# A change to a kernel

A Trainium2 kernel in raw Bass for eight cores. Each change is traced through the code before it is run; then its result is given, and at the end why.

## The inputs

From the reference program:

~~~python
kernel_name = 'mk_xattn_ffn_d4_seqx_r8_79cab8'
~~~

The reference program's inputs, by name, type and shape, before any split over the cores:

~~~text
x: float32 [2, 512, 128]
ctx_1024: float32 [2, 77, 128]
mask_Bx1x1xS2_ik0: int32 [2, 1, 1, 77]
mask_1x1xSxS2_fk0: float32 [1, 1, 512, 77]
mask_Bx1xS2_ik1: int32 [2, 1, 77]
L0_xattn_fc_w: float32 [128, 128]
L0_xattn_fc_b: float32 [128]
L0_ffn_W1: float32 [512, 128]
L0_ffn_b1: float32 [512]
L0_ffn_W2: float32 [128, 512]
L0_ffn_b2: float32 [128]
L1_xattn_Wq: float32 [128, 1024]
L1_xattn_bq: float32 [1024]
L1_xattn_Wk: float32 [128, 1024]
L1_xattn_bk: float32 [1024]
L1_xattn_Wv: float32 [128, 1024]
L1_xattn_bv: float32 [1024]
L1_xattn_Wo: float32 [1024, 128]
L1_xattn_bo: float32 [128]
L1_ffn_gate_w: float32 [512, 128]
L1_ffn_up_w: float32 [512, 128]
L1_ffn_down_w: float32 [128, 512]
L1_ffn_s_in: float32 [1]
L1_ffn_s_in_down: float32 [1]
L2_xattn_Wq: float32 [128, 128]
L2_xattn_bq: float32 [128]
L2_xattn_Wk: float32 [128, 128]
L2_xattn_bk: float32 [128]
L2_xattn_Wv: float32 [128, 128]
L2_xattn_bv: float32 [128]
L2_xattn_Wp: float32 [128, 128]
L2_xattn_bp: float32 [128]
L2_ffn_ln1_w: float32 [4, 128]
L2_ffn_ln2_w: float32 [4, 128]
L2_ffn_wq: float32 [4, 128, 1024]
L2_ffn_wk: float32 [4, 128, 256]
L2_ffn_wv: float32 [4, 128, 256]
L2_ffn_wo: float32 [4, 1024, 128]
L2_ffn_wr: float32 [4, 128, 8]
L2_ffn_wg: float32 [4, 8, 128, 256]
L2_ffn_wu: float32 [4, 8, 128, 256]
L2_ffn_wd: float32 [4, 8, 256, 128]
L3_ffn_gate_w: float32 [8, 128]
L3_ffn_w1: float32 [8, 512, 128]
L3_ffn_w2: float32 [8, 128, 512]
L3_ffn_w3: float32 [8, 512, 128]
~~~

## The kernel

This version passes the check below. Parts that the changes do not touch are left out, as marked.

~~~python
from contextlib import ExitStack
import numpy as np
import concourse.bass as bass
from concourse import mybir
F32 = mybir.dt.float32
BF16 = mybir.dt.bfloat16
F32R = mybir.dt.float32r
U32 = mybir.dt.uint32
I32 = mybir.dt.int32
ALU = mybir.AluOpType
ACT = mybir.ActivationFunctionType
AX = mybir.AxisListType
P = 128
NCORES = 8
NB, SEQ = 2, 512
QUARTERS = NCORES // NB
NT = SEQ // P
HALVES = 2
TPH = NT // HALVES
HS = TPH * P
# ... lines 21 to 28 left out
L = 4
LAST = L - 1
NG = 4
HD = 64
NE = 8
# ... lines 34 to 40 left out
HPG = NH // NG
VC = HD + 1
ROT = 4
# ... lines 44 to 51 left out
OWN_HALF = HALVES
KEYS, PAIR0, PAIR1, VALUES = range(4)
# ... lines 54 to 61 left out
def half_cols(h):
    return slice(half_tiles(h)[0] * P, (half_tiles(h)[-1] + 1) * P)
# ... lines 64 to 68 left out
def query_cols(l, qt):
    return slice(0, P) if l == LAST else slice(qt * P, (qt + 1) * P)
# ... lines 71 to 76 left out
def projections(l, h):
    if l < LAST:
        return (KEYS, PAIR0, PAIR1, VALUES)
    return (PAIR0, PAIR1) if h == OWN_HALF else (KEYS, VALUES)
def transformer_steps():
    steps = []
    def at(slot, part, *key):
        steps.append((slot, part, key))
    def normed(slot, l, w, h):
        at(slot, "square", l, w, h)
        at(slot + 0, "rsqrt", l, w, h)
# ... lines 88 to 94 stand in the diff
                at(slot, "project", l, first_of_pair(g), h, j)
                at(slot + 0.85, "values_out", l, first_of_pair(g), h)
            return
        at(slot, "project", l, g, h, j)
        at(slot + 0.37, "rotate", l, g, h, j)
        at(slot + 0.55, "rope", l, g, h, j)
        at(slot + 1.22, "high", l, g, h, j)
        at(slot + 1.82, "low", l, g, h, j)
    def project_group(slot, step, l, g, h):
        for n, j in enumerate(projections(l, h)):
            project(slot + step * n, l, g, h, j)
# ... lines 106 to 123 left out
    def route(slot, l, h):
        at(slot, "route", l, h)
        at(slot + 0.82, "top", l, h)
        at(slot + 0.93, "top_exp", l, h)
        at(slot + 1.22, "blend", l, h)
    def output(slot, l, h):
        at(slot, "wo", l, h)
        at(slot + 1.46, "add_attn", l, h)
# ... lines 132 to 281 left out
    for l in range(LAST):
# ... lines 283 to 285 left out
        route(end + 4.33, l, 0)
# ... lines 287 to 299 left out
        after = (-7.5, -2.92, 1.16, 8.83) if l > 0 else (-8, -2.1, 5.24, 8.86)
# ... lines 301 to 307 left out
        route(start + 6.13, l, 1)
# ... lines 309 to 311 left out
    normed(start + 1.75, LAST, 0, OWN_HALF)
    ready = []
    for g in range(NG):
        project_group(start + 2.54 + 1.57 * g, 2.65, LAST, g, 1)
        ready.append(project_group(start + 3.33 + 2.66 * g, 0.4, LAST, g, OWN_HALF) + 0.45)
    end = attend(start + 9.44, layer_sweeps(LAST), ready)
    output(end + 0.51, LAST, OWN_HALF)
    route(end + 11.82, LAST, OWN_HALF)
    return [(part, key) for _, part, key in sorted(steps, key=lambda s: s[0])]
STEPS = transformer_steps()
GROUP = {"query_weights_high": "splits_high", "weights4_high": "splits_high", "context_high": "splits_high",
# ... lines 323 to 325 left out
         "absolute_sums": "weights_dve", "mean_scale": "weights_dve", "absolute_max3": "weights_dve",
         "matrix_max3": "weights_dve", "scales3": "weights_dve",
# ... lines 328 to 331 left out
for part, key in STEPS:
    group = GROUP.get(part, part)
    counts[group] = NUMBER[part, key] = counts.get(group, 0) + 1
BY_NUMBER = {(part, n): key for (part, key), n in NUMBER.items()}
READER = {"ln_features": "x_low", "maxima": "maxima_out", "context_turn": "context_features", "stage_out": "add",
# ... lines 337 to 343 stand in the diff
SPARE_USERS = [(part, key) for part, key in STEPS if part in READER and part not in IN_WIDE]
WIDE_USERS = [(part, key) for part, key in STEPS if part in IN_WIDE]
TURN = {step: n for users in (SPARE_USERS, WIDE_USERS) for n, step in enumerate(users)}
assert [key for part, key in STEPS if part == "rows"] == [(i, pair) for i in range(len(SWEEPS)) for pair in range(2)]
def reader_of(part, key):
    return ("values_out", key[0:3]) if part == "project" and key[3] == VALUES else (READER[part], key)
def number(part, *key):
    return NUMBER[part, key]
def last_projection(l, g):
    return max([number("project", l, g, 1, j) for j in (KEYS, PAIR0, PAIR1)] +
               [number("project", l, first_of_pair(g), 1, VALUES)])
def rope_slot(*key):
    return (number("rotate", *key) - 1) % ROT
def spare_bank(part, *key):
    return (4, 7)[TURN[part, key] % 2]
# ... lines 359 to 375 left out
def transformer_program(nc, a, out):
    with ExitStack() as ctx:
# ... lines 378 to 383 left out
        bank = [psum[:, i, :] for i in range(8)]
# ... lines 385 to 388 left out
        xnT = sb("xnT", [P, (NT + 1) * P])
        x_high, x_low = (sb(f"x_{part}", [P, (NT + 1) * P], F32R) for part in ("high", "low"))
        own_cols = slice(OWN * P, (OWN + 1) * P)
# ... lines 392 to 408 left out
        ln_w = sb("ln_w", [P, 2, L])
# ... lines 410 to 426 left out
        top = sb("top", [P, NT, NE])
# ... lines 428 to 467 left out
        def value_scales3(i, cols, by_block=False):
# ... lines 469 to 527 left out
        aw_high, aw_low = (sb(f"aw_{part}", [P, AW_SLOTS, AW_SPLIT], F32R) for part in ("high", "low"))
        rope = sb("rope", [P, 4, SEQ])
        rope_own = sb("rope_own", [P, 2, P])
        rot_c, rot_s = (sb(f"rot_{part}", [P, ROT, HS]) for part in ("cos", "sin"))
        q_parts = sb("q_parts", [P, NG, HPG, HS], F32R)
        k_high, k_low = (sb(f"k_{part}", [P, NG, SEQ], F32R) for part in ("high", "low"))
# ... lines 534 to 540 left out
        with ExitStack() as parts:
            w_high, w_low = (parts.enter_context(nc.sbuf_tensor(f"w_{part}", [P, NE, 2 * FF2], F32R)) for part in ("high", "low"))
# ... lines 543 to 554 left out
        splits_high, splits_low, prepared, prepared_out, weights_dve = (
            sem(n) for n in ("splits_high", "splits_low", "prepared", "prepared_out", "weights_dve"))
# ... lines 557 to 577 left out
        squared, sq_ready, rms_rstd, rms_xn, rms_tp, rms_xT, xh_ready, xl_ready = (
            sem(n) for n in ("squared", "squares_ready", "rms_rstd", "rms_xn", "rms_tp", "rms_xT", "x_high", "x_low"))
        awh_ready, awl_ready, wh_ready, wl_ready = (sem(n) for n in ("aw_high", "aw_low", "w_high", "w_low"))
        projected, rotated, rope_done, high_ready, low_ready, v_ready = (
            sem(n) for n in ("projected", "rotated", "rope_done", "high_ready", "low_ready", "values_ready"))
        rows_full, max_done, shift_ready, block_full, block_exp, block_used = (
            sem(n) for n in ("rows_full", "max_done", "shift_ready", "block_full", "block_exp", "block_used"))
        sums_inv, out_normed, out_turned, oT2_ready, ao_full, attn_added, attn_clipped = (
            sem(n) for n in ("sums_inverted", "out_normed", "out_turned", "outT_ready", "attn_out_full", "attn_added", "attn_clipped"))
        lg_full, lg_read, top_gap, top_exp = (sem(n) for n in ("logits_full", "logits_read", "top_gap", "top_exp"))
# ... lines 588 to 592 left out
        SCORES3, TURNED3, OUT3, LOGITS3 = 1, 2, 3, 4
        SHIFTED3, NORMED3, READ3, GAP3 = 1, 2, 3, 4
        EXP3, COPIED3, MIXED3 = 1, 2, 3
        stored = sem("stored")
# ... lines 597 to 603 stand in the diff
            def __init__(self, eng, s):
                self.eng, self.s, self.n = eng, s, 0
            def __call__(self, ins):
# ... lines 607 to 611 left out
        def tok(n):
            return slice(n * P, (n + 1) * P)
# ... lines 614 to 621 left out
        def rotary(t, slot, l, h, j):
            return t[:, slot, 0:P if h == OWN_HALF else HS]
        def angles(h, j, part):
            if h == OWN_HALF:
                return rope_own[:, part, :]
            return rope[:, 2 * (j == KEYS) + part, half_cols(h)]
        block = ctx.enter_context(nc.Block())
        @block.sync
        def _(sp):
# ... lines 631 to 653 left out
            sp.dma_start(ln_w[:, :, :], a["ln_w"]).then_inc(ld_3, 16)
# ... lines 655 to 676 left out
            for l in range(L):
                if l > 0:
                    sp.wait_ge(ao_full, number("wo", l - 1, 1))
                sp.dma_start(wo_sb[:, :, :], a["wo"][l]).then_inc(ld_wo, 16)
# ... lines 681 to 696 left out
        def _(pool):
# ... lines 698 to 733 left out
            def ln_rsqrt(s, h):
                cols = slice(TPH * h, TPH * (h + 1))
                pool.wait_ge(ln_stats, number("ln_stats", s, h))
                link(pool.tensor_scalar(var_eps[:, cols], mean_var[:, cols, 1], EPS, None, ALU.add))
                pool.tensor_tensor(rstd[:, cols], var_eps[:, cols], half_power[:, :], ALU.pow).then_inc(ln_rstd, 1)
            def ternary_weights(m):
                ROUND = 1.5 * 2.0 ** 23
                w = (w1T[:, :], w2T[:, :, :].rearrange("p c n -> p (c n)"))[m]
                pool.wait_ge(weights_dve, number("mean_scale"))
                link(pool.tensor_scalar(w, w, wrec[:, m:m + 1], ROUND, ALU.mult, ALU.add))
                link(pool.tensor_scalar(w, w, ROUND, 1.0, ALU.subtract, ALU.min))
                pool.tensor_scalar(w1_ternary[:, :] if m == 0 else w, w, -1.0, None, ALU.max).then_inc(ternary_done, 1)
            def scale_weights3(m):
                w = nvw[:, m, :].rearrange("p (n b) -> p n b", b=BLOCK)
                pool.wait_ge(weights_dve, number("scales3"))
                link(pool.tensor_tensor(w, w, block_scales3(3, m), ALU.mult))
                pool.tensor_scalar(w, w, 6.0, -6.0, ALU.min, ALU.max).then_inc(w3_scaled, 1)
            def round_levels(to, values, round_by, scales):
                link(pool.tensor_tensor(values, values, round_by, ALU.add))
                link(pool.tensor_tensor(values, values, round_by, ALU.subtract))
# ... lines 754 to 757 left out
            def round_hidden3(t):
                pool.wait_ge(binades, number("binades_hidden3", t))
                if t >= TPH:
# ... lines 761 to 766 stand in the diff
                elif part == "constants":
                    later_constants()
                elif part == "keys_low":
# ... lines 770 to 784 left out
                elif part == "rsqrt":
                    tiles = half_tiles(key[2])
                    cols = slice(tiles[0], tiles[-1] + 1)
                    pool.wait_ge(sq_ready, number("square", *key))
                    pool.tensor_tensor(rstd[:, cols], var_eps[:, cols], half_power[:, 0:len(tiles)], ALU.pow).then_inc(rms_rstd, 1)
                elif part == "rope":
                    l, g, h, j = key
                    slot = rope_slot(*key)
                    to_c, to_s, angle = rotary(rot_c, slot, l, h, j), rotary(rot_s, slot, l, h, j), angles(h, j, 1)
                    pool.wait_ge(rotated, number("rotate", *key))
                    link(pool.tensor_tensor(to_s, to_s, angle, ALU.mult))
                    pool.tensor_tensor(to_c, to_c, to_s, ALU.add).then_inc(rope_done, 1)
                elif part == "shift":
# ... lines 798 to 800 left out
                    pool.wait_ge(*last_done)
                    for n in range(2):
                        mine = slice(HD * n, HD * (n + 1))
                        cols = slice(query_cols_in_half(l, qt).start + HD * n, query_cols_in_half(l, qt).start + HD * (n + 1))
                        ins = pool.tensor_tensor(q_shift[HD:P, g, :, cols],
                                                 ident[mine, mine].unsqueeze(1).broadcast_to([HD, HPG, HD]),
                                                 negmax[mine, i % 3, :].unsqueeze(2).broadcast_to([HD, HPG, HD]), ALU.mult)
                        if n == 0:
# ... lines 809 to 814 stand in the diff
                pool.wait_ge(ln_stats, k)
                link(pool.tensor_scalar(var_eps[:, OWN:OWN + 1], mean_var[:, OWN:OWN + 1, 1], EPS, None, ALU.add))
                pool.tensor_tensor(rstd[:, OWN:OWN + 1], var_eps[:, OWN:OWN + 1], half_power[:, 0:1], ALU.pow)\
                    .then_inc(ln_rstd, 1)
        @block.tensor
        def _(pe):
# ... lines 821 to 825 left out
            def take_spare(part, key, n):
                wait_read(SPARE_USERS, part, key)
                return bank[spare_bank(part, *key)][:, 0:n]
# ... lines 829 to 831 left out
            def three_passes(to, w, cols):
                pe.matmul(to, w[0], x_high[:, cols], start=True, stop=False)
                pe.matmul(to, w[1], x_high[:, cols], start=False, stop=False)
                return pe.matmul(to, w[0], x_low[:, cols], start=False, stop=True)
# ... lines 836 to 852 left out
            def context_rows(s, t):
                n = number("context_rows", s, t)
                pe.wait_ge(early_low, number("x_low", s, t // TPH))
# ... lines 856 to 864 left out
                for b, (h0, nh) in enumerate(((0, HPB), (HPB, HPB), (2 * HPB, NH - 2 * HPB))):
                    pe.matmul(bank[b][:, 0:nh * SC], x_high[:, tok(t)], kB_high[:, h0 * SC:(h0 + nh) * SC], start=True, stop=False)
# ... lines 867 to 935 left out
            def ternary_up(h, pair):
                to = take_spare("ternary_up", (h, pair), 2 * HS)
                pe.wait_ge(early_low, number("x_low", 1, h))
# ... lines 939 to 954 left out
            def query2(h, c):
                to = take_spare("query2", (h, c), 2 * HS)
                pe.wait_ge(early_low, number("x_low", 2, h))
# ... lines 958 to 1023 left out
            def query4(h):
                to = take_spare("query4", (h,), HS)
                pe.wait_ge(early_low, number("x_low", 4, h))
                pe.wait_ge(splits_low, number("weights4_low"))
                three_passes(to, (l2wq_high[:, :], l2wq_low[:, :]), half_cols(h)).then_inc(q4_full, 1)
            def features(l, w, h):
                to = take_spare("features", (l, w, h), len(half_tiles(h)) * P)
                pe.wait_ge(rms_xn, number("scale", l, w, h))
                for i, t in enumerate(half_tiles(h)):
                    mm = pe.transpose(to[:, tok(i)], xn[:, t, :], ident[:, :])
                mm.then_inc(rms_tp, 1)
            def project(l, g, h, j):
                tiles = half_tiles(h)
# ... lines 1037 to 1042 stand in the diff
                        mm = pe.matmul(to[:, tok(i)], xnT[:, tok(t)], aw[:, g:g + 2, AW_V:AW_V + HD], start=True, stop=True)
                else:
                    pe.wait_ge(awl_ready, number("aw_low", l, g))
                    o = AW_K if j == KEYS else (j - 1) * P
                    mm = three_passes(to, (aw_high[:, g, o:o + P], aw_low[:, g, o:o + P]), half_cols(h))
                mm.then_inc(projected, 1)
            def rows(i, pair):
                l, g, qt = SWEEPS[i]
                n = sweep_keys(i)
                if l == LAST:
                    pe.wait_ge(low_ready, number("low", l, g, 1, KEYS))
                    pe.wait_ge(low_ready, number("low", l, g, OWN_HALF, PAIR1))
                else:
                    pe.wait_ge(low_ready, number("low", l, g, qt // TPH, PAIR1))
# ... lines 1057 to 1065 left out
                for e in range(2):
                    to = bank[pair][:, e * n:(e + 1) * n] if pair_in_bank(i) else bank[e][:, 0:n]
                    pe.matmul(to, q_parts[:, g, 2 * pair + e, query_cols_in_half(l, qt)], k_high[:, g, 0:n],
# ... lines 1069 to 1079 left out
            def score_block(b):
# ... lines 1081 to 1083 left out
                q = q_parts[:, g, :, query_cols_in_half(l, qt)]
# ... lines 1085 to 1090 left out
                pe.matmul(to, k_high[:, g, tok(kb)], q, start=True, stop=False)
# ... lines 1092 to 1096 left out
                pe.matmul(to, k_low[:, g, tok(kb)], q_shift[:, g, :, query_cols_in_half(l, qt)],
                          start=False, stop=True).then_inc(block_full, 1)
            def block_values(b):
# ... lines 1100 to 1103 left out
                pe.wait_ge(v_ready, number("values_out", l, first_of_pair(g), kb // TPH))
# ... lines 1105 to 1121 left out
            def output_projection(l, h):
                tiles = half_tiles(h)
                to = take_spare("wo", (l, h), len(tiles) * P)
                pe.wait_ge(ld_wo, l * 16 + 16)
                pe.wait_ge(oT2_ready, number("out", [i for i in layer_sweeps(l) if SWEEPS[i][2] in tiles][-1]))
                for i, t in enumerate(tiles):
                    for j in range(8):
                        mm = pe.matmul(to[:, tok(i)], oT2[:, j, query_cols(l, t)], wo_sb[:, j, :], start=(j == 0), stop=(j == 7))
# ... lines 1130 to 1136 stand in the diff
                mm.then_inc(lg_full, 1)
            def expert_up(l, h, e):
                n = expert_number(l, h, e)
                pe.wait_ge(wl_ready, number("w_low", l, e))
                pe.wait_ge(xl_ready, number("tokens_low", l, 1, h))
# ... lines 1142 to 1147 left out
                for up in range(2):
                    for c in range(2):
                        cc = slice(up * FF2 + c * P, up * FF2 + (c + 1) * P)
                        mm = three_passes(bank[gate_bank(n) + up][:, c * HS:(c + 1) * HS],
                                          (w_high[:, e, cc], w_low[:, e, cc]), half_cols(h))
# ... lines 1153 to 1166 left out
            def own_experts(base, chunks, weights, loaded):
# ... lines 1168 to 1177 left out
                for k in range(base, base + NE):
# ... lines 1179 to 1182 left out
                    for up in range(2):
                        for c in range(chunks):
                            mm = pe.matmul(bank[2 * up + k % 2][:, tok(c)], w[:, (up * chunks + c) * P:(up * chunks + c + 1) * P],
                                           xnT[:, own_cols], start=True, stop=True)
# ... lines 1187 to 1191 left out
            for part, key in STEPS:
# ... lines 1193 to 1208 left out
                elif part == "mean":
                    to = take_spare("mean", (), 2)
                    pe.wait_ge(consts_pool, 3)
                    pe.wait_ge(weights_dve, number("absolute_sums"))
                    pe.matmul(to, ones[:, :], wsum[:, :], start=True, stop=True).then_inc(mean_full, 1)
                elif part == "turn_max3":
                    to = take_spare("turn_max3", (), P)
                    pe.wait_ge(weights_dve, number("absolute_max3"))
                    pe.transpose(to[0:3, :], wmax[:, :], ident[:, :]).then_inc(max3_full, 1)
                elif part == "spread_max3":
                    to = take_spare("spread_max3", (), 3)
                    pe.wait_ge(weights_dve, number("matrix_max3"))
# ... lines 1221 to 1277 left out
            pe.matmul(bank[0][:, 0:SC], xnT[:, own_cols], ctxT[:, :], start=True, stop=True).then_inc(products3, 1)
# ... lines 1279 to 1284 left out
            pe.matmul(bank[7][:, 0:NE], xnT[:, own_cols], router3[:, :], start=True, stop=True).then_inc(products3, 1)
# ... lines 1286 to 1289 left out
        def _(act):
            def early_high_part(s, h):
                b = spare_bank("ln_features", s, h)
                act.wait_ge(features_full, number("ln_features", s, h))
                nc.scalar.copy(x_high[:, half_cols(h)], bank[b][:, 0:HS]).then_inc(early_high, 1)
            def context_probs(s, h, pair):
                b = wide_bank("context_scores", s, h, pair)
                act.wait_ge(ctx_full, number("context_scores", s, h, pair))
                nc.scalar.activation(probsT[:, h, 2 * pair:2 * pair + 2, :], bank[b].rearrange("p (c n) -> p c n", c=2),
                                     ACT.Exp, scale=(float(P) if s == 0 else 8.0) ** -0.5).then_inc(ctx_exp, 1)
            def relu(h, pair):
                b = spare_bank("ternary_up", h, pair)
# ... lines 1302 to 1307 left out
            def query2_out(h, c):
                b = spare_bank("query2", h, c)
                act.wait_ge(q2_full, number("query2", h, c))
                act.wait_ge(prepared_out, number("values_of2_out", 1))
                for i, j in enumerate((2 * c, 2 * c + 1)):
                    ins = nc.scalar.activation(q2[:, j, half_cols(h)], bank[b][:, i * HS:(i + 1) * HS], ACT.Identity,
                                               bias=l1bqk[:, 0, j:j + 1])
                ins.then_inc(q2_out, 1)
            def turn2_out(t, r):
# ... lines 1317 to 1320 left out
                nc.scalar.copy(probs2T[:, 4 * r:4 * r + 4, tok(t % TPH)],
                               bank[b][0:SC, :].rearrange("p (i n) -> p i n", i=4)).then_inc(t2_out, 1)
            def values2_out(h, j):
                b = spare_bank("values2", h, j)
# ... lines 1325 to 1328 left out
                nc.scalar.copy(out2[:, j, :], bank[b][:, 0:HS]).then_inc(v2_out, 1)
            def silu3(t):
# ... lines 1331 to 1334 left out
                nc.scalar.activation(sgate[:, t % TPH, :], bank[b], ACT.Silu, scale=alpha[:, 0:1]).then_inc(silu3_done, 1)
            def turn3_out(t):
                b = spare_bank("turn3", t)
                act.wait_ge(hqT_full, number("turn3", t))
                if t >= TPH:
                    act.wait_ge(out_full, number("stage_out", 3, t // TPH - 1))
                nc.scalar.copy(hqT_bf[:, t % TPH, :], bank[b].bitcast(BF16)[:, 0:512]).then_inc(hqT_ready, 1)
            def tokens_out(l, w, h):
# ... lines 1343 to 1352 stand in the diff
                    act.wait_ge(x_updated, number("add", 2, 1))
                else:
                    act.wait_ge(projected, last_projection(l - 1, g))
                nc.scalar.copy(aw_high[:, g, :], aw[:, g, 0:AW_SPLIT]).then_inc(awh_ready, 1)
            def expert_weights_high(l, e):
# ... lines 1358 to 1360 left out
                nc.scalar.copy(w_high[:, e, :], stream[:, e, 0:2 * FF2]).then_inc(wh_ready, 1)
            def values_out(l, g, h):
                act.wait_ge(projected, number("project", l, g, h, VALUES))
                if h == 0 and l > 0:
                    act.wait_ge(block_used, FIRST_BLOCK[SWEEPS.index((l - 1, g + 1, TPH)) + 1])
                nc.scalar.copy(v_ones[:, g:g + 2, TPH * h:TPH * (h + 1), 0:HD].rearrange("p g t d -> p t g d"),
                               bank[spare_bank("project", l, g, h, VALUES)][:, 0:HS].rearrange("p (t g d) -> p t g d", t=TPH, g=2))\
                    .then_inc(v_ready, 1)
            def high_part(l, g, h, j):
                slot = rope_slot(l, g, h, j)
# ... lines 1371 to 1373 left out
                if j == KEYS:
                    ins = nc.scalar.copy(k_high[:, g, half_cols(h)], rot_c[:, slot, :])
                else:
                    cols = slice(0, P if h == OWN_HALF else HS)
                    if h == 1:
                        act.wait_ge(block_full, number("block", FIRST_BLOCK[SWEEPS.index((l, g, 0)) + 1] - 1))
                    for e in range(2):
                        mine = slice(64 * e, 64 * e + 64)
                        head = rotary(rot_c, slot, l, h, j)[mine]
                        nc.scalar.copy(q_shift[0:HD, g, 2 * (j - 1) + e, cols], head)
                        ins = nc.scalar.copy(q_parts[mine, g, 2 * (j - 1) + e, cols], head)
                ins.then_inc(high_ready, 1)
# ... lines 1386 to 1390 left out
            def out_features(i):
                l, g, qt = SWEEPS[i]
                act.wait_ge(out_turned, number("turn", i))
                nc.scalar.copy(oT2[:, 2 * g:2 * g + 2, query_cols(l, qt)],
# ... lines 1395 to 1402 left out
            nc.scalar.copy(bias_w[0:SC, 0:HK].rearrange("p (h k) -> p h k", h=NH),
                           ident[0:SC, 0:SC].unsqueeze(1).broadcast_to([SC, NH, SC]))
            nc.scalar.copy(bias_w[MAX_ROW:BIAS_ROWS, 0:HK].rearrange("p (h k) -> p h k", h=NH),
                           ident[MAX_ROW:BIAS_ROWS, MAX_ROW:BIAS_ROWS].unsqueeze(2).broadcast_to([NH, NH, SC])).then_inc(consts_act, 1)
            for part, key in STEPS:
                if part == "context_high":
# ... lines 1409 to 1414 left out
                    nc.scalar.copy(kc_high[:, :], (ctxT if s == 0 else kv_small)[:, :]).then_inc(splits_high, 1)
                elif part == "x_high":
                    early_high_part(*key)
                elif part == "maxima_out":
                    s, h = key
                    act.wait_ge(maxima_full, number("maxima", s, h))
                    nc.scalar.copy(bias_m[MAX_ROW:BIAS_ROWS, s // 4, half_cols(h)],
                                   bank[spare_bank("maxima", s, h)][MAX_ROW:BIAS_ROWS, 0:HS]).then_inc(maxima_out, 1)
                elif part == "context_probs":
                    context_probs(*key)
                elif part == "context_features":
                    s, h = key
                    act.wait_ge(ctx_turned, number("context_turn", s, h))
                    nc.scalar.copy(ctx_oT[:, h, :], bank[spare_bank("context_turn", s, h)][:, 0:HS]).then_inc(ctx_oT_ready, 1)
                elif part == "relu":
                    relu(*key)
                elif part == "query_weights_high":
                    act.wait_ge(ld_1, 80)
                    nc.scalar.copy(l1wq_high[:, :], l1wq).then_inc(splits_high, 1)
                elif part == "query2_out":
                    query2_out(*key)
                elif part == "probs2":
                    t = key[0]
                    act.wait_ge(s2_shifted, number("shift2", t))
                    nc.scalar.activation(probs2[:, t % 3, :], probs2[:, t % 3, :], ACT.Exp, scale=0.125).then_inc(s2_exp, 1)
# ... lines 1440 to 1443 left out
                elif part == "weights3_out":
                    m = key[0]
                    act.wait_ge(wT_full, m + 1)
                    nc.scalar.copy(wT_bf[:, m, :], bank[wide_bank("weights3", m)].bitcast(BF16)[:, 0:512]).then_inc(wT_ready, 1)
                elif part == "input3_out":
                    h = key[0]
                    act.wait_ge(xqT_full, number("input3", h))
                    nc.scalar.copy(xqT_bf[:, h, :], bank[spare_bank("input3", h)].bitcast(BF16)[:, 0:HS]).then_inc(xqT_ready, 1)
# ... lines 1452 to 1455 left out
                elif part == "weights4_high":
                    act.wait_ge(ld_2, 80)
                    nc.scalar.copy(l2wq_high[:, :], l2w[:, 0, :]).then_inc(splits_high, 1)
                elif part == "query4_high":
                    h = key[0]
                    act.wait_ge(q4_full, number("query4", h))
                    nc.scalar.activation(x_high[:, half_cols(h)], bank[spare_bank("query4", h)][:, 0:HS], ACT.Identity,
# ... lines 1463 to 1468 stand in the diff
                    expert_weights_high(*key)
                elif part == "values_out":
                    values_out(*key)
                elif part == "high":
# ... lines 1473 to 1477 left out
                elif part == "top_exp":
                    nt = len(half_tiles(key[1]))
                    act.wait_ge(top_gap, number("top", *key))
# ... lines 1481 to 1488 left out
            def own_features_out(k):
                act.wait_ge(own_tp, k)
                nc.scalar.copy(xnT[:, own_cols], bank[7][:, 0:P]).then_inc(own_xT, 1)
# ... lines 1492 to 1495 left out
            nc.scalar.copy(probs3T[:, :], bank[3][0:SC, 0:P]).then_inc(probs_exp3, 1)
# ... lines 1497 to 1501 left out
        def _(dve):
# ... lines 1503 to 1514 left out
            def layer_norm(s, h):
                dve.wait_ge(ln_rstd, number("ln_rsqrt", s, h))
                dve.wait_ge(ln_stats, number("ln_stats", s, h))
                for t in half_tiles(h):
                    ins = nc.vector.tensor_scalar((y if s == 5 else xn)[:, t, :], x[:, t, :], mean_var[:, t, 0:1], rstd[:, t:t + 1],
                                                  ALU.subtract, ALU.mult)
                ins.then_inc(xn_ready, 1)
            def early_low_part(s, h):
                b = spare_bank("ln_features", s, h)
                dve.wait_ge(early_high, number("x_high", s, h))
                nc.vector.tensor_tensor(x_low[:, half_cols(h)], bank[b][:, 0:HS], x_high[:, half_cols(h)].bitcast(F32),
                                        ALU.subtract).then_inc(early_low, 1)
            def context_low(s):
# ... lines 1528 to 1530 left out
                nc.vector.tensor_tensor(kc_low[:, :], (ctxT if s == 0 else kv_small)[:, :], kc_high[:, :].bitcast(F32),
                                        ALU.subtract).then_inc(splits_low, 1)
# ... lines 1533 to 1588 left out
            def shift2(t):
# ... lines 1590 to 1601 left out
                nc.vector.tensor_tensor(pr[:, 2 * HPB:NH, :], three_banks(1),
                                        m[:, 2 * HPB:NH].unsqueeze(2).broadcast_to([P, NH - 2 * HPB, SC]),
                                        ALU.subtract).then_inc(s2_shifted, 1)
# ... lines 1605 to 1626 left out
            def quantise(to, src, g, cols):
# ... lines 1628 to 1631 left out
                nc.vector.tensor_tensor(blocks_of(to), values, value_scales3(1, cols), ALU.mult).then_inc(quantised, 1)
            def absolute_max3():
# ... lines 1634 to 1636 left out
                nc.vector.tensor_reduce(wmax[:, :], block_scales3(0), AX.X, ALU.max).then_inc(weights_dve, 1)
            def matrix_max3():
                dve.wait_ge(max3_full, 1)
                link(nc.vector.tensor_reduce(gmax[:, :], bank[spare_bank("turn_max3")][0:3, 0:P], AX.X, ALU.max))
                nc.vector.tensor_copy(gmax_rows[:, :], gmax[:, :].broadcast_to([3, P])).then_inc(weights_dve, 1)
            def scales3():
# ... lines 1643 to 1660 left out
                nc.vector.tensor_scalar(rq, rq, 1.0 + 2.0 ** -22, None, ALU.mult).then_inc(weights_dve, 1)
                dve.wait_ge(weights_dve, number("scales3"))
# ... lines 1663 to 1695 left out
            def rms_square(l, w, h):
                tiles = half_tiles(h)
                cols = slice(tiles[0], tiles[-1] + 1)
# ... lines 1699 to 1705 left out
                nc.vector.tensor_scalar(var_eps[:, cols], sq_sum[:, cols], 1.0 / P, EPS, ALU.mult,
# ... lines 1707 to 1715 left out
            def add_attention(l, h):
                b = spare_bank("wo", l, h)
                part = own_or_half(y, h)
                dve.wait_ge(ao_full, number("wo", l, h))
                nc.vector.tensor_tensor(part.rearrange("p t d -> p (t d)"), part.rearrange("p t d -> p (t d)"),
                                        bank[b][:, 0:P * len(half_tiles(h))], ALU.add).then_inc(attn_added, 1)
                dve.wait_ge(attn_added, number("add_attn", l, h))
                nc.vector.tensor_scalar(part, part, 100.0, -100.0, ALU.min, ALU.max).then_inc(attn_clipped, 1)
                dve.wait_ge(attn_clipped, number("add_attn", l, h))
# ... lines 1725 to 1737 left out
            def top_two(nt, b, read_sem, reads, gap_sem=None):
# ... lines 1739 to 1741 left out
                for t in range(nt):
                    ins = nc.vector.max(top[:, t, :], logits[:, t, :])
                link(ins)
                gap = nc.vector.tensor_tensor(rt[:, 0, 0:nt], top[:, 0:nt, 1], top[:, 0:nt, 0], ALU.subtract)
                if gap_sem is not None:
                    gap.then_inc(gap_sem, 1)
                for t in range(nt):
                    ins = nc.vector.max_index(top_i[:, t, :], top[:, t, :], logits[:, t, :])
# ... lines 1750 to 1753 left out
                link(nc.vector.tensor_tensor(hot[:, 3, 0:nt, :], hot[:, 3, 0:nt, :], w2.unsqueeze(2).broadcast_to([P, nt, NE]), ALU.mult))
                link(nc.vector.tensor_tensor(to.rearrange("p e t -> p t e"), hot[:, 2, 0:nt, :],
                                             hot[:, 3, 0:nt, :], ALU.add))
# ... lines 1757 to 1764 stand in the diff
                                        ALU.subtract).then_inc(awl_ready, 1)
            def expert_weights_low(l, e):
                dve.wait_ge(wh_ready, number("w_high", l, e))
                nc.vector.tensor_tensor(w_low[:, e, :], stream[:, e, 0:2 * FF2],
                                        w_high[:, e, :].bitcast(F32), ALU.subtract).then_inc(wl_ready, 1)
            PARTNER = [(i + 16) % 32 for i in range(32)]
            def rotate(l, g, h, j):
                slot, m = rope_slot(l, g, h, j), number("rotate", l, g, h, j)
                to_c, to_s, angle = rotary(rot_c, slot, l, h, j), rotary(rot_s, slot, l, h, j), angles(h, j, 0)
                b = spare_bank("project", l, g, h, j)
                n = angle.shape[-1]
                dve.wait_ge(projected, number("project", l, g, h, j))
                if m == 1:
                    dve.wait_ge(ld_rope, 48)
                if m > ROT:
# ... lines 1780 to 1799 stand in the diff
                if pair_in_bank(i):
                    scores = bank[pair][:, 0:2 * n].rearrange("p (e n) -> p e n", e=2)
                dve.wait_ge(rows_full, number("rows", i, pair))
                if i >= 3:
# ... lines 1804 to 1806 left out
            def normalise(i):
                out_sums = bank[5 + i % 2][:, 0:HPG * VC].rearrange("p (h d) -> p h d", h=HPG)
                dve.wait_ge(block_used, FIRST_BLOCK[i + 1])
                nc.vector.reciprocal(sum_rec[:, i % 2, :], out_sums[:, :, HD]).then_inc(sums_inv, 1)
# ... lines 1811 to 1813 left out
                nc.vector.tensor_tensor(attn_out[:, i % 2, :].rearrange("p (h d) -> p h d", h=HPG), out_sums[:, :, 0:HD],
                                        sum_rec[:, i % 2, :].unsqueeze(2).broadcast_to([P, HPG, HD]), ALU.mult).then_inc(out_normed, 1)
            def choose(l, h):
                nt = len(half_tiles(h))
                dve.wait_ge(lg_full, number("route", l, h))
                top_two(nt, spare_bank("route", l, h), lg_read, number("top", l, h), top_gap)
                one_hot(2, 0, nt)
                link(one_hot(3, 1, nt))
            def choice_weights(l, h):
                nt = len(half_tiles(h))
                to = comb_own[:, :, :] if h == OWN_HALF else comb[:, h, :, :]
# ... lines 1825 to 1865 left out
            for part, key in STEPS:
# ... lines 1867 to 1893 left out
                elif part == "absolute_sums":
                    dve.wait_ge(ld_f, 48)
                    nc.vector.tensor_reduce(wsum[:, 0:1], w1T[:, :], AX.X, ALU.add, apply_absolute_value=True)
                    nc.vector.tensor_reduce(wsum[:, 1:2], w2T[:, :, :], AX.XY, ALU.add, apply_absolute_value=True).then_inc(weights_dve, 1)
                elif part == "mean_scale":
# ... lines 1899 to 1901 left out
                    nc.vector.reciprocal(wrec[:, :], wrec[:, :]).then_inc(weights_dve, 1)
                elif part == "query_weights_low":
                    dve.wait_ge(splits_high, number("query_weights_high"))
                    nc.vector.tensor_tensor(l1wq_low[:, :], l1wq, l1wq_high[:, :].bitcast(F32), ALU.subtract).then_inc(splits_low, 1)
                elif part == "keys2_out":
                    keys2_placed(*key)
                elif part == "values_of2_out":
                    n = key[0]
                    cols = slice(n * 512, (n + 1) * 512)
                    dve.wait_ge(prepared, number("values_of2", n))
                    nc.vector.tensor_tensor(v2[:, cols], bank[wide_bank("values_of2", n)][0:SC, :], l1bv[:, cols], ALU.add).then_inc(prepared_out, 1)
# ... lines 1913 to 1918 left out
                elif part == "matrix_max3":
                    matrix_max3()
                elif part == "scales3":
                    scales3()
# ... lines 1923 to 1932 left out
                elif part == "weights4_low":
                    dve.wait_ge(splits_high, number("weights4_high"))
                    nc.vector.tensor_tensor(l2wq_low[:, :], l2w[:, 0, :], l2wq_high[:, :].bitcast(F32), ALU.subtract).then_inc(splits_low, 1)
                elif part == "keys_values4_out":
                    keys_values4_out(*key)
                elif part == "query4_low":
                    h = key[0]
                    dve.wait_ge(q4_high, number("query4_high", h))
                    nc.vector.scalar_tensor_tensor(x_low[:, half_cols(h)], bank[spare_bank("query4", h)][:, 0:HS], l2bqk[:, 0:1],
                                                   x_high[:, half_cols(h)].bitcast(F32), ALU.add, ALU.subtract).then_inc(q4_low, 1)
                elif part == "ones_beside_values":
                    dve.wait_ge(x_updated, number("add", 3, 1))
                    nc.vector.memset(v_ones[:, :, :, HD:VC], 1.0)
                    nc.vector.memset(k_low[HD:P, :, :].bitcast(F32), 1.0)
# ... lines 1947 to 1955 left out
                elif part == "scale":
                    rms_scale(*key)
                elif part == "tokens_low":
                    tokens_low(*key)
                elif part == "aw_low":
                    attn_weights_low(*key)
                elif part == "w_low":
# ... lines 1963 to 1970 stand in the diff
                    normalise(*key)
                elif part == "add_attn":
                    add_attention(*key)
                elif part == "top":
# ... lines 1975 to 1989 left out
            def own_norm(k):
# ... lines 1991 to 1994 left out
                nc.vector.tensor_scalar(xn[:, OWN, :], x[:, OWN, :], mean_var[:, OWN, 0:1], rstd[:, OWN:OWN + 1],
                                        ALU.subtract, ALU.mult).then_inc(own_xn, 1)
# ... lines 1997 to 2006 left out
            nc.vector.tensor_scalar(probs3[:, :], probs3[:, :], max3[:, :], None, ALU.subtract).then_inc(shifts3, 1)
# ... lines 2008 to 2021 left out
            for i in range(2):
                best = top[:, 0, i:i + 1].broadcast_to([P, NE])
# ... lines 2024 to 2031 left out
            nc.vector.tensor_tensor(hbits2[:, 1, :], hbits2[:, 1, :], hbits[:, :], ALU.subtract).then_inc(shifts3, 1)
# ... lines 2033 to 2079 left out
    cores = []
    for core in range(NCORES):
# ... lines 2082 to 2096 left out
    cores = host_layout({k: np.asarray(t) for k, t in inputs.items()})
# ... lines 2098 to 2103 left out
~~~

## The check

Each version is built for the chip and then run in the instruction-level simulator with its race detector on. The run must end, and the outputs must be finite and agree with the reference within bounds. A version can fail by a data race, a semaphore race, a deadlock, NaN or inf, wrong values, a read of memory that it has not written, or a refusal by the build. The simulator fills memory that was never written with NaN and refuses most reads of bytes that still belong to an earlier tile. The race detector takes semaphore waits and drains, with what follows from them, as order. Queue order serves between TensorE's matmuls and transposes, except in the row-tile case below; on another engine it does not order a compute instruction's write after an earlier compute instruction's read, whatever the distance. It also counts as data races, when nothing orders them, two engines on one PSUM bank and 32-partition quadrant, reads included; two matmuls from different row tiles of one tiling mode into one bank and quadrant; and two Pool instructions in which different Q7 cores both read or both write the same 16 partitions, the cores being counted from each operand's start partition. A wait on an engine's compute instruction covers its earlier compute instructions. Most reads of SBUF or PSUM bytes last written under another tensor's name are refused, padding included.

## Change 1, to the kernel above

~~~diff
--- before.py
+++ after.py
@@ -88,7 +88,8 @@
         at(slot + 0.49, "scale", l, w, h)
         at(slot + 0.81, "features", l, w, h)
         at(slot + 1.2, "tokens", l, w, h)
-        at(slot + 1.79, "tokens_low", l, w, h)
+        at(slot + 1.3, "tokens_low", l, w, h)
+        at(slot + 1.36, "tokens_copy", l, w, h)
     def project(slot, l, g, h, j):
         if j == VALUES:
             if g == values_at(l, g, h):
@@ -337,7 +338,7 @@
           "ternary_up": "relu", "query2": "query2_out", "values2": "values2_out", "input3": "input3_out",
           "turn3": "turn3_out", "keys_values4": "keys_values4_out", "query4": "query4_low", "mean": "mean_scale",
           "turn_max3": "matrix_max3", "spread_max3": "scales3",
-          "features": "tokens", "project": "rotate", "wo": "add_attn", "route": "top",
+          "features": "tokens_copy", "project": "rotate", "wo": "add_attn", "route": "top",
           "context_scores": "context_probs", "spread": "place", "keys2": "keys2_out", "values_of2": "values_of2_out",
           "turn2": "turn2_out", "gate3": "silu3", "up3": "hidden3", "weights3": "weights3_out"}
 IN_WIDE = ("context_scores", "spread", "keys2", "values_of2", "turn2", "gate3", "up3", "weights3")
@@ -597,7 +598,7 @@
         read_signal = {"x_low": early_low, "maxima_out": maxima_out, "context_features": ctx_oT_ready, "add": x_updated,
                        "relu": relu_done, "query2_out": q2_out, "values2_out": v2_out, "input3_out": xqT_ready,
                        "turn3_out": hqT_ready, "keys_values4_out": prepared_out, "query4_low": q4_low, "mean_scale": weights_dve,
-                       "matrix_max3": weights_dve, "scales3": weights_dve, "tokens": rms_xT, "rotate": rotated, "values_out": v_ready, "add_attn": attn_added, "top": lg_read,
+                       "matrix_max3": weights_dve, "scales3": weights_dve, "tokens_copy": rms_xT, "rotate": rotated, "values_out": v_ready, "add_attn": attn_added, "top": lg_read,
                        "context_probs": ctx_exp, "place": placed, "keys2_out": prepared_out, "values_of2_out": prepared_out,
                        "turn2_out": t2_out, "silu3": silu3_done, "hidden3": hid_done, "weights3_out": wT_ready}
         class Link:
@@ -761,6 +762,24 @@
                     pool.wait_ge(hqT_full, number("turn3", t - TPH))
                 round_levels(blocks_of(hq_bf[:, t % TPH, :]), *(blocks_of(nvt_values[:, i, hidden_cols3(t)]) for i in range(2)),
                              value_scales3(1, hidden_cols3(t)))
+            def low_part(l, g, h, j):
+                slot = rope_slot(l, g, h, j)
+                pool.wait_ge(high_ready, number("high", l, g, h, j))
+                pool.wait_ge(*last_done)
+                if j == KEYS:
+                    cols = half_cols(h)
+                    ins = pool.tensor_tensor(k_low[0:HD, g, cols], rot_c[0:HD, slot, :], k_high[0:HD, g, cols].bitcast(F32),
+                                                  ALU.subtract)
+                else:
+                    cols = slice(0, P if h == OWN_HALF else HS)
+                    for e in range(2):
+                        mine, other = slice(64 * e, 64 * e + 64), slice(64 - 64 * e, 128 - 64 * e)
+                        head = q_parts[:, g, 2 * (j - 1) + e, cols]
+                        ins = pool.tensor_tensor(head[other], rotary(rot_c, slot, l, h, j)[mine], head[mine].bitcast(F32), ALU.subtract)
+                        if e == 0:
+                            link(ins)
+                ins.then_inc(low_ready, 1)
+                pool.wait_ge(low_ready, number("low", l, g, h, j))
             for part, key in STEPS:
                 if part == "ln_rsqrt":
                     ln_rsqrt(*key)
@@ -809,6 +828,8 @@
                             link(ins)
                     ins.then_inc(shift_ready, 1)
                     pool.wait_ge(shift_ready, number(part, *key))
+                elif part == "low":
+                    low_part(*key)
                 if part in ("ln_rsqrt", "rope", "rsqrt"):
                     last_done = ({"ln_rsqrt": ln_rstd, "rope": rope_done, "rsqrt": rms_rstd}[part], number(part, *key))
             for k in (NUMBER_OF_NORMS + 1, NUMBER_OF_NORMS + 2):
@@ -1037,6 +1058,7 @@
                 to = take_spare("project", (l, g, h, j), len(tiles) * P)
                 pe.wait_ge(xl_ready, number("tokens_low", l, 0, h))
                 if j == VALUES:
+                    pe.wait_ge(rms_xT, number("tokens_copy", l, 0, h))
                     for group in (g, g + 1):
                         pe.wait_ge(ld_aw[group], 16 * (l + 1))
                     for i, t in enumerate(tiles):
@@ -1130,7 +1152,7 @@
                 mm.then_inc(ao_full, 1)
             def route(l, h):
                 to = take_spare("route", (l, h), len(half_tiles(h)) * NE)
-                pe.wait_ge(rms_xT, number("tokens", l, 1, h))
+                pe.wait_ge(rms_xT, number("tokens_copy", l, 1, h))
                 pe.wait_ge(ld_3, 80)
                 for i, t in enumerate(half_tiles(h)):
                     mm = pe.matmul(to[:, i * NE:(i + 1) * NE], xnT[:, tok(t)], router[:, l, :], start=True, stop=True)
@@ -1343,10 +1365,13 @@
                 cols = half_cols(h)
                 act.wait_ge(rms_tp, number("features", l, w, h))
                 act.wait_ge(ld_3, 80)
+                turned = bank[spare_bank("features", l, w, h)][:, 0:cols.stop - cols.start]
+                nc.scalar.activation(x_high[:, cols], turned, ACT.Copy, scale=ln_w[:, w, l:l + 1]).then_inc(xh_ready, 1)
+            def tokens_copy(l, w, h):
+                cols = half_cols(h)
+                act.wait_ge(xl_ready, number("tokens_low", l, w, h))
                 nc.scalar.activation(xnT[:, cols], bank[spare_bank("features", l, w, h)][:, 0:cols.stop - cols.start], ACT.Copy,
                                      scale=ln_w[:, w, l:l + 1]).then_inc(rms_xT, 1)
-                act.wait_ge(rms_xT, number("tokens", l, w, h))
-                nc.scalar.copy(x_high[:, cols], xnT[:, cols]).then_inc(xh_ready, 1)
             def attn_weights_high(l, g):
                 act.wait_ge(ld_aw[g], 16 * (l + 1))
                 if l == 0:
@@ -1463,6 +1488,8 @@
                                          bias=l2bqk[:, 0:1]).then_inc(q4_high, 1)
                 elif part == "tokens":
                     tokens_out(*key)
+                elif part == "tokens_copy":
+                    tokens_copy(*key)
                 elif part == "aw_high":
                     attn_weights_high(*key)
                 elif part == "w_high":
@@ -1757,8 +1784,9 @@
             def tokens_low(l, w, h):
                 cols = half_cols(h)
                 dve.wait_ge(xh_ready, number("tokens", l, w, h))
-                nc.vector.tensor_tensor(x_low[:, cols], xnT[:, cols], x_high[:, cols].bitcast(F32),
-                                        ALU.subtract).then_inc(xl_ready, 1)
+                turned = bank[spare_bank("features", l, w, h)][:, 0:cols.stop - cols.start]
+                nc.vector.scalar_tensor_tensor(x_low[:, cols], turned, ln_w[:, w, l:l + 1], x_high[:, cols].bitcast(F32),
+                                               ALU.mult, ALU.subtract).then_inc(xl_ready, 1)
             def attn_weights_low(l, g):
                 dve.wait_ge(awh_ready, number("aw_high", l, g))
                 nc.vector.tensor_tensor(aw_low[:, g, :], aw[:, g, 0:AW_SPLIT], aw_high[:, g, :].bitcast(F32),
@@ -1780,20 +1808,6 @@
                     dve.wait_ge(low_ready, number("low", *BY_NUMBER["rotate", m - ROT]))
                 nc.vector.tensor_tensor(to_c, bank[b][:, 0:n], angle, ALU.mult)
                 nc.vector.stream_shuffle(to_s, bank[b][:, 0:n], PARTNER).then_inc(rotated, 1)
-            def low_part(l, g, h, j):
-                slot = rope_slot(l, g, h, j)
-                dve.wait_ge(high_ready, number("high", l, g, h, j))
-                if j == KEYS:
-                    cols = half_cols(h)
-                    ins = nc.vector.tensor_tensor(k_low[0:HD, g, cols], rot_c[0:HD, slot, :], k_high[0:HD, g, cols].bitcast(F32),
-                                                  ALU.subtract)
-                else:
-                    cols = slice(0, P if h == OWN_HALF else HS)
-                    for e in range(2):
-                        mine, other = slice(64 * e, 64 * e + 64), slice(64 - 64 * e, 128 - 64 * e)
-                        head = q_parts[:, g, 2 * (j - 1) + e, cols]
-                        ins = nc.vector.tensor_tensor(head[other], rotary(rot_c, slot, l, h, j)[mine], head[mine].bitcast(F32), ALU.subtract)
-                ins.then_inc(low_ready, 1)
             def row_max(i, pair):
                 n = sweep_keys(i)
                 scores = psum[:, 0:2, 0:n]
@@ -1963,8 +1977,6 @@
                     expert_weights_low(*key)
                 elif part == "rotate":
                     rotate(*key)
-                elif part == "low":
-                    low_part(*key)
                 elif part == "max":
                     row_max(*key)
                 elif part == "normalise":
~~~

### Trace

1. Hunks in order.
 - Schedule: `tokens_low` moves from +1.79 to +1.3; a new step `tokens_copy` is at +1.36.
 - `READER` and `read_signal`: the reader of a `features` spare bank (4 or 7) becomes `tokens_copy`, signalled by `rms_xT`.
 - Pool: gains `low_part` (`k_low`, `q_parts`, `rot_c`, `high_ready`, `low_ready`) and its dispatch.
 - PE: values projections and `route` wait for `tokens_copy` on `rms_xT`.
 - ACT: `tokens` writes `x_high` straight from PSUM; `tokens_copy` writes `xnT` after `xl_ready`.
 - DVE: `tokens_low` reads PSUM and `ln_w`; `low_part` and its dispatch go.

2. Counting. `counts[group]` is built from `STEPS`. Every `normed` emits one `tokens`, one `tokens_low` and one `tokens_copy`, at fixed offsets. The k-th `normed` in slot order is therefore the k-th of each: first 1, second 2, and so on. `xh_ready` rises in `tokens`, `rms_xT` in `tokens_copy`, each on ACT in `STEPS` order. An unprinted wait of the old form `rms_xT, number("tokens", ...)` would ask for the same count and still mean that `xnT` is written.

3. Do three engines meet on the spare bank? PE transposes, then `mm.then_inc(rms_tp, 1)`. ACT waits `rms_tp`, reads, and increments `xh_ready`. DVE has `dve.wait_ge(xh_ready, number("tokens", l, w, h))`, reads and increments `xl_ready`. ACT then has `act.wait_ge(xl_ready, number("tokens_low", l, w, h))`, reads again and increments `rms_xT`. The next PE user of that bank waits for the reader through `wait_read`, now `tokens_copy`. The accesses form a chain PE, ACT, DVE, ACT, PE with a wait at each link. The Trainium skill's PSUM page makes even read against read a collision, and this chain leaves no such pair.

4. Is the new DVE instruction legal, and is `ln_w` loaded? `scalar_tensor_tensor` takes one PSUM tensor, a [P,1] SBUF scalar and `x_high` in SBUF, all starting at partition 0. At most one tensor is in PSUM and the SBUF inputs share a quadrant. `ln_w` is loaded on `ld_3`; ACT waits for 80 there before `xh_ready`, so DVE inherits it. Arithmetic is PSUM times weight minus the rounded `x_high`, the same remainder as before up to fp32 rounding.

5. Old readers of overwritten data. Within `STEPS`, `xnT` is read by PE in values projections and `route`. For w=1, `features(l,1,h)` follows the values projection of w=0 on PE, and ACT waited on `rms_tp` before `tokens_copy`; for the next layer it follows `route`. `x_high` and `x_low` are overwritten behind the same `rms_tp`. The previous DVE read of `x_high` is covered because PE consumers waited on `xl_ready`. New reads of `xnT` by PE wait for `tokens_copy`; query and key projections use only `x_high` and `x_low`, after `xl_ready`. Nothing is open.

6. Can ACT's new wait close a cycle? `tokens_copy` needs only `tokens_low`, 0.06 earlier in slot. That step needs `tokens`, 0.1 earlier on ACT. For the last layer: normed at start+1.75 gives features 2.56, tokens 2.95, low 3.05, copy 3.11. The first own projection is at 3.33, after the copy; formerly its low part came at 3.54. The `route` and half-layer slots are partly left out, so a wait pointing slightly forward in `STEPS` cannot be ruled out from print, but its window is now 0.16 for `xnT` and shorter than before for `x_low`.

7. Pool `low_part`, legality. `k_low`, `q_parts`, `rot_c` are SBUF tensors, so Pool may reach them. In the pair case e=0 reads partitions 0–63 and writes 64–127; e=1 reads 64–127 and writes 0–63. The printed `shift` already writes `q_shift[HD:P]` from `ident[mine, mine]`, which begins at partition 0 for n=0. Shapes match: [64,256] for a half, [64,128] for the own half. `last_done` is assigned in the enclosing function, so the closure sees the current pair.

8. Pool cores. Cores are counted from operand start, so an operand starting at 64 puts other cores on partitions 64–127 than a 128-partition `rope` does. Before: `pool.wait_ge(*last_done)` waits for the newest `rope` or `rsqrt`. Between e=0 and e=1: `link(ins)`. After: `pool.wait_ge(low_ready, number("low", l, g, h, j))`. `shift` likewise ends with its own wait. For a sequence rope 5, low 2, rope 6, the wait on `rope_done` 5 stands before low 2, and low 2 is complete before rope 6. The skill's GPSIMD page says consecutive Pool instructions are no barrier; these waits supply it.

9. Does losing DVE order break `rot_c` reuse? Slots cycle by 4: rotate 1 uses slot 0, rotate 5 slot 0 again. `dve.wait_ge(low_ready, number("low", *BY_NUMBER["rotate", m - ROT]))` waits for low of rotate 1. It was a same-engine wait and is now a real Pool one. Low follows `high_ready`, which follows rope, so both other readers are covered. Earlier, DVE itself would have hung had rotate 5 stood before low 1 in `STEPS`, so the order has no cycle; the last rotate obeys the same.

10. Other things the old DVE queue gave. PE readers of `q_parts` and `k_low`: ACT overwrites parts of the same `q_parts` heads and the matching `k_high` columns first, for h=1 after the printed `block_full` wait, whose increment sits on the matmul that reads `k_low`. Pool follows through `high_ready`. Other guards in `high_part` are left out. The ones `memset` in `k_low[HD:P]` was also signalled by DVE's `low_ready`; now PE gets it through Pool's wait for DVE's `rotated`, provided the memset precedes that in `STEPS`. It waits on `add` 3, ahead of stages 4 and 5, which fits; its slot is unprinted.

11. Semaphore sharing. `low_ready` now has only Pool as incrementer and the DVE dispatch for `low` is gone, so there is no double count. PE waits in `rows` keep their numbers, since no `low` slot changed.

12. Weighing. No printed access is left unordered. The riskiest new one is the partition-shifted Pool subtraction in `low_part`, closed by `pool.wait_ge(*last_done)`, `link(ins)` and the trailing `low_ready` wait. The remaining doubt is in unprinted slots and guards. The forecast is a pass.

Verdict before the run: it passes the check (chance of passing: 82 in 100).

### Result

The version passed the check.

## Why change 1 passed

A near version failed with a data race:

~~~text
RaceCondition: Serialization hazard (Pool instruction with Q7 core 4 writing SBUF partitions 64-79 then Pool instruction with Q7 core 0 writing SBUF partitions 64-79): the earlier instruction is Pool instruction #94 and engine Pool is only synchronized with Pool instructions through #93 when the current instruction issues; two Q7 cores both reading, or both writing, the same 16 SBUF partitions at the same time can corrupt data and hang the Pool engine (seen on trn2 hardware). Make the Pool engine wait for the earlier instruction's completion before it issues the current one.
Earlier instruction:
[cut]
~~~

From that version to this one:

~~~diff
--- before.py
+++ after.py
@@ -89,6 +89,6 @@
         at(slot + 0.81, "features", l, w, h)
         at(slot + 1.2, "tokens", l, w, h)
-        at(slot + 1.6, "tokens_low", l, w, h)
-        at(slot + 1.85, "tokens_copy", l, w, h)
+        at(slot + 1.3, "tokens_low", l, w, h)
+        at(slot + 1.36, "tokens_copy", l, w, h)
     def project(slot, l, g, h, j):
         if j == VALUES:
@@ -766,4 +766,5 @@
                 slot = rope_slot(l, g, h, j)
                 pool.wait_ge(high_ready, number("high", l, g, h, j))
+                pool.wait_ge(*last_done)
                 if j == KEYS:
                     cols = half_cols(h)
@@ -776,5 +777,8 @@
                         head = q_parts[:, g, 2 * (j - 1) + e, cols]
                         ins = pool.tensor_tensor(head[other], rotary(rot_c, slot, l, h, j)[mine], head[mine].bitcast(F32), ALU.subtract)
+                        if e == 0:
+                            link(ins)
                 ins.then_inc(low_ready, 1)
+                pool.wait_ge(low_ready, number("low", l, g, h, j))
             for part, key in STEPS:
                 if part == "ln_rsqrt":
~~~

The riskiest place is `low_part` moved onto Pool. For a pair with e = 0, `head[other]` starts at partition 64, so Q7 core 0 writes partitions 64–79. In a 128-partition Pool instruction such as `rope`'s `pool.tensor_tensor(to_c, to_c, to_s, ALU.add)`, core 4 writes them.

The deciding rule comes from the check and the message: two Pool instructions in which different cores write the same 16 partitions need a completion wait between them. The GPSIMD page supplies the cause: consecutive Pool instructions are no barrier between cores.

`pool.wait_ge(high_ready, ...)` concerns this key's `high`; it need not cover a newer `rope` or `rsqrt`. `pool.wait_ge(*last_done)` does, since `last_done` is reset after each of those.

The near version lacked that line; it also lacked the `link` and the trailing wait, and had later slots for `tokens_low` and `tokens_copy`. Its message has core 4 writing 64–79, then core 0, with Pool synchronized only through #93 while the earlier instruction is #94. That is likely a 128-partition write such as the end of a `rope`, followed by the e = 0 write; the pair is not named.

The trailing `pool.wait_ge(low_ready, ...)` guards the reverse order, a `low` followed by a full-width read; no version that lacks it alone is run. `link(ins)` separates e = 0 from e = 1, where cores 0–3 take swapped halves for reading and writing, so this rule asks for no wait there.

On a chip. No chip run of this version is shown, and a pass in the simulator leaves that open.

The trace in hindsight. The forecast was right. Step 10 is wrong on one point: the printed `block_full` wait for h = 1 stands only in the query branch of `high_part`, so it does not stand before the `k_high` copy, and any guard there is among the left-out lines. 

Step 8 decided it: it took the cores from the operand's start and named the wait before, the link between and the wait after. The near version's message bears out the first of these. The simulator pass settles the doubts of steps 6 and 10 for this check: the unprinted slots form no cycle, and the ones `memset` and the unprinted guards in `high_part` leave no reported race. Step 9's "`high_ready`, which follows rope" rested on left-out lines of `high_part`, and step 8's use of `link` on the left-out body of its class.

To carry over. When partition-shifted work moves from VectorE to Pool, count the Q7 cores from each operand's start partition, and look for a completion wait against the newest full-width Pool instruction before it and the next one after it.
